# A change to a kernel

A Trainium2 kernel in Tile for eight cores. Each change is traced through the code before it is run; then its result is given, and at the end why.

## The inputs

The reference program's inputs, by name, type and shape, before any split over the cores:

~~~text
x: bfloat16 [1, 48, 48, 768]
L0_conv_qkv_w: bfloat16 [768, 2304]
L0_conv_qkv_b: bfloat16 [2304]
L0_conv_proj_w: bfloat16 [768, 768]
L0_conv_proj_b: bfloat16 [768]
L0_conv_rel_pos_h: bfloat16 [95, 64]
L0_conv_rel_pos_w: bfloat16 [95, 64]
L0_conv_ln1_g: bfloat16 [768]
L0_conv_ln1_b: bfloat16 [768]
L0_conv_ln2_g: bfloat16 [768]
L0_conv_ln2_b: bfloat16 [768]
L0_conv_mlp_w1: bfloat16 [768, 3072]
L0_conv_mlp_b1: bfloat16 [3072]
L0_conv_mlp_w2: bfloat16 [3072, 768]
L0_conv_mlp_b2: bfloat16 [768]
L1_conv_w1: bfloat16 [2, 8, 96, 96]
L1_conv_b1: bfloat16 [2, 8, 96]
L1_conv_w2: bfloat16 [2, 8, 96, 96]
L1_conv_b2: bfloat16 [2, 8, 96]
~~~

## The kernel

This version passes the check below. Lines that stand in the diff are not repeated here, as marked.

~~~python
import numpy as np
import ml_dtypes
# ... lines 3 to 8 stand in the diff
ACTF = mybir.ActivationFunctionType
ALL = ("core_a", "core_b", "hbm")
NTOK, C, HD, NH = 2304, 768, 64, 12
G = [list(range(8))]
LAM = 0.01
def input_shard_spec():
    return {
        "L1_conv_w1": (None, ALL, None, None),
        "L1_conv_b1": (None, ALL, None),
        "L1_conv_w2": (None, ALL, None, None),
        "L1_conv_b2": (None, ALL, None),
    }
def _bf(a):
    return np.ascontiguousarray(np.asarray(a, dtype=np.float64).astype(np.float32)).astype(ml_dtypes.bfloat16)
VBASE = [0, 13, 26, 40]
def _variant(c):
    return min(c // 5, 3)
def _constants():
    out = {}
    out["ident"] = _bf(np.eye(128))
    out["anti"] = _bf(np.eye(95)[::-1])
    k = np.arange(NTOK)
    kh, kw = k // 48, k % 48
    oh = np.zeros((62, NTOK))
    oh[kw, k] = 1.0
    base = np.array([VBASE[_variant(c)] for c in k // 128])
    oh[48 + kh - base, k] = 1.0
    out["onehot"] = _bf(oh)
    s = 1.0 / np.sqrt(48.0)
    w = np.arange(48)
    f = np.arange(25)
    fw = np.exp(-2j * np.pi * np.outer(w, f) / 48) * s
    m = np.zeros((2, 48, 25, 2, 2))
    for h2 in range(2):
        m[h2, :, :, 0, h2] = fw.real
        m[h2, :, :, 1, h2] = fw.imag
    out["dftw"] = _bf(m.reshape(96, 100))
    h = np.array([6 * R + 2 * mm + h2 for mm in range(3) for R in range(8) for h2 in range(2)])
    kh_ = np.arange(48)
    fh = np.exp(-2j * np.pi * np.outer(h, kh_) / 48) * s
    a = np.zeros((2, 48, 2, 2, 48))
    b = np.zeros_like(a)
    for q in range(2):
        a[q, :, 0, q, :] = fh.real
        a[q, :, 1, q, :] = fh.imag
        b[q, :, 0, q, :] = -fh.imag
        b[q, :, 1, q, :] = fh.real
    out["dfth_a"] = _bf(a.reshape(96, 192))
    out["dfth_b"] = _bf(b.reshape(96, 192))
    gh = np.conj(fh).T
    gh = gh.reshape(48, 24, 2)
    a = np.zeros((2, 48, 24, 2, 2, 2))
    b = np.zeros_like(a)
    for q in range(2):
        a[q, :, :, q, 0, :] = gh.real
        a[q, :, :, q, 1, :] = gh.imag
        b[q, :, :, q, 0, :] = -gh.imag
        b[q, :, :, q, 1, :] = gh.real
    out["idfth_a"] = _bf(a.reshape(96, 192))
    out["idfth_b"] = _bf(b.reshape(96, 192))
    al = np.full(25, 2.0)
    al[0] = al[24] = 1.0
    ang = 2 * np.pi * np.outer(f, w) / 48
    gr = al[:, None] * np.cos(ang) * s
    gi = -al[:, None] * np.sin(ang) * s
    gi[0] = 0
    gi[24] = 0
    m = np.zeros((25, 2, 2, 2, 48))
    for h2 in range(2):
        m[:, 0, h2, h2, :] = gr
        m[:, 1, h2, h2, :] = gi
    out["idftw"] = _bf(m.reshape(100, 96))
    return out
def kernel(tc, ins, outs):
    nc = tc.nc
    from contextlib import ExitStack
# ... lines 85 to 94 stand in the diff
    cp = es.enter_context(tc.tile_pool(name="const", bufs=1))
    ps1_pool = tc.tile_pool(name="ps1", bufs=8, space=bass.MemoryType.PSUM)
    ps1 = ps1_pool.__enter__()
    def one(name):
        return ps1.tile([128, 512], F32, tag="one", name=name)
    def load_const(k, eng=nc.gpsimd):
        h = consts[k]
        t = cp.tile(list(h.shape), BF, name="s_" + k)
        eng.dma_start(out=t[:], in_=h[:, :])
        return t
    x = ins["x"][0].rearrange("h w c -> (h w) c")
    wq = ins["L0_conv_qkv_w"].rearrange("(c p) (t h d) -> p c t h d", p=128, t=3, h=NH)
    qb = ins["L0_conv_qkv_b"].rearrange("(t h d o) -> d t h o", t=3, h=NH, o=1)
    xp = es.enter_context(tc.tile_pool(name="xch", bufs=1))
    wa_pool = tc.tile_pool(name="wta", bufs=1)
    wpool = wa_pool.__enter__()
    attn_pool = tc.tile_pool(name="attn", bufs=1, side="right")
    ap = attn_pool.__enter__()
    early_pool = tc.tile_pool(name="early", bufs=1, side="right")
    ep = early_pool.__enter__()
# ... lines 115 to 143 stand in the diff
    nc.vector.memset(mhalf[:], -0.5)
    pwarm = one("pwarm")
# ... lines 146 to 165 stand in the diff
    qraw = ep.tile([128, NTOK], BF, tag="wgq", name="qraw")
    rB = ep.tile([128, NTOK], F32, name="rB")
    V = ap.tile([128, 18, 2, 65], BF, name="V")
    nc.gpsimd.memset(V[:, :, :, 64:65], 1.0)
    def bsl(b):
        return slice(b * BT, (b + 1) * BT)
    rstds, pqs = {}, {}
    def square(b):
        sq = ep.tile([128, 6, BT], BF, name="sq", bufs=2)
        nc.scalar.activation(sq[:, 0:3, :], xT[:, 0:3, bsl(b)], ACTF.Square)
        nc.vector.tensor_tensor(out=sq[:, 3:6, :], in0=xT[:, 3:6, bsl(b)], in1=xT[:, 3:6, bsl(b)], op=ALU.mult)
        return sq
    def vpass(b, sq):
        pv = one("pv")
        pv3 = pv[:, 0:390].rearrange("p (t n) -> p t n", t=3)
        for t in range(3):
            ts = slice(b * BT + t * 128, b * BT + (t + 1) * 128)
            for c in range(6):
                nc.tensor.matmul(pv3[:, t, 0:129], lhsT=xT[:, c, ts], rhs=wc[:, c, 256:385],
                                 start=(c == 0), stop=(c == 5))
        for t in range(3):
            for c in range(6):
                nc.tensor.matmul(pv3[:, t, 129:130], lhsT=sq[:, c, t * 128:(t + 1) * 128], rhs=ones[:, 0:1],
                                 start=(c == 0), stop=(c == 5))
        st = ep.tile([128, 2, 3], F32, name="st", bufs=3)
        nc.vector.tensor_copy(out=st[:], in_=pv3[:, :, 128:130].rearrange("p t s -> p s t"))
        msq = ep.tile([128, 3], F32, name="msq", bufs=3)
        nc.vector.scalar_tensor_tensor(out=msq[:], in0=st[:, 0, :], scalar=-1.0 / C, in1=st[:, 0, :],
                                       op0=ALU.mult, op1=ALU.mult)
        nc.vector.tensor_tensor(out=msq[:], in0=msq[:], in1=st[:, 1, :], op=ALU.add)
# ... lines 196 to 203 stand in the diff
        rstds[b] = rhi
    def qmm(b):
        pq = one("pq")
        for c in range(6):
            nc.tensor.matmul(pq[:, 0:BT], lhsT=wc[:, c, 0:128], rhs=xT[:, c, bsl(b)], start=(c == 0), stop=(c == 5))
        pqs[b] = pq
# ... lines 210 to 216 stand in the diff
        pk = one("pk")
        for c in range(6):
            nc.tensor.matmul(pk[:, 0:BT], lhsT=wc[:, c, 128:256], rhs=xT[:, c, bsl(b)], start=(c == 0), stop=(c == 5))
        for s, K in enumerate((KA, KB)):
            hs = slice(s * 64, (s + 1) * 64)
            nc.vector.scalar_tensor_tensor(out=K[0:64, bsl(b)], in0=pk[hs, 0:BT], scalar=0.125,
                                           in1=rB[hs, bsl(b)], op0=ALU.mult, op1=ALU.mult)
# ... lines 224 to 235 stand in the diff
                for c in range(6):
                    nc.tensor.matmul(pb[0:64, j:j + 1], lhsT=wraw[:, c, 3 + j, :], rhs=b1n[:, c:c + 1],
                                     start=(c == 0), stop=(c == 5))
            nc.vector.tensor_tensor(out=bias[:, 0:1], in0=pb[:, 0:1], in1=qvb[:, 0, :], op=ALU.add)
            nc.vector.tensor_tensor(out=bias[0:64, 1:3], in0=pb[0:64, 1:3], in1=qvb[0:64, 1:3, 0], op=ALU.add)
            prel = one("prel")
            for j in range(2):
# ... lines 243 to 310 stand in the diff
    pbr = wpool.tile([96, 2, 768], BF, name="pbr")
    nc.sync.dma_start(out=pbr[:, 0, :], in_=ins["L0_conv_proj_b"][:].unsqueeze(0).broadcast_to([96, 768]))
    nc.sync.dma_start(out=pbr[:, 1, :], in_=ins["L0_conv_mlp_b2"][:].unsqueeze(0).broadcast_to([96, 768]))
    g2 = cp.tile([128, 6], BF, name="g2")
    nc.sync.dma_start(out=g2[:], in_=ins["L0_conv_ln2_g"].rearrange("(c p) -> p c", p=128))
    b2n = cp.tile([128, 6], BF, name="b2n")
    nc.sync.dma_start(out=b2n[:], in_=ins["L0_conv_ln2_b"].rearrange("(c p) -> p c", p=128))
    g2f = cp.tile([128, 6], F32, name="g2f")
    nc.gpsimd.tensor_copy(out=g2f[:], in_=g2[:])
    b2f = cp.tile([128, 6], F32, name="b2f")
    nc.gpsimd.tensor_copy(out=b2f[:], in_=b2n[:])
    bm1 = cp.tile([128, 24], BF, name="bm1")
# ... lines 323 to 328 stand in the diff
    idfth_a = load_const("idfth_a", nc.sync)
    idfth_b = load_const("idfth_b", nc.sync)
    idftw = load_const("idftw", nc.sync)
    f1 = cp.tile([96, 2, 96], BF, name="f1")
    nc.sync.dma_start(out=f1[:], in_=ins["L1_conv_w1"][:, 0].rearrange("r i o -> i r o"))
    f1n = cp.tile([96, 2, 96], BF, name="f1n")
    nc.gpsimd.tensor_scalar(out=f1n[:, 0, :], in0=f1[:, 1, :], scalar1=-1.0, scalar2=None, op0=ALU.mult)
    nc.gpsimd.tensor_copy(out=f1n[:, 1, :], in_=f1[:, 0, :])
    f2 = cp.tile([97, 2, 96], BF, name="f2")
    nc.sync.dma_start(out=f2[0:96], in_=ins["L1_conv_w2"][:, 0].rearrange("r i o -> i r o"))
    nc.sync.dma_start(out=f2[96:97], in_=ins["L1_conv_b2"][:, 0, :].unsqueeze(0))
    f2n = cp.tile([96, 2, 96], BF, name="f2n")
    nc.gpsimd.tensor_scalar(out=f2n[:, 0, :], in0=f2[0:96, 1, :], scalar1=-1.0, scalar2=None, op0=ALU.mult)
    nc.gpsimd.tensor_copy(out=f2n[:, 1, :], in_=f2[0:96, 0, :])
    fb1 = cp.tile([96, 2, 1], BF, name="fb1")
    for r in range(2):
        nc.sync.dma_start(out=fb1[:, r, :], in_=ins["L1_conv_b1"][r, 0, :].unsqueeze(1))
    fb1f = cp.tile([96, 2], F32, name="fb1f")
    nc.gpsimd.tensor_copy(out=fb1f[:], in_=fb1[:, :, 0])
    OTA = xp.tile([64, 8, 288], BF, name="OTA")
# ... lines 349 to 355 stand in the diff
    ps2_pool = tc.tile_pool(name="ps2", bufs=1, space=bass.MemoryType.PSUM, reuse_waits="tile")
    ps2 = ps2_pool.__enter__()
    def a2a(dst, src):
        with tc.collective(replica_groups=G, shared_outs=[dst], sems=1) as cc:
            (recv,) = cc.sems
            inc = cc.remote_dma_broadcast_einops(dst, src, remote_sem=recv, rearrange="R p S f -> S p R f")
            cc.wait_inc(recv, inc, acquire=[dst])
    slots = [(KA, QA, 6, OTA), (KB, QB, 3, OTB)]
    steps = [(s, qb_, g) for s in range(2) for qb_ in range(slots[s][2]) for g in range(6)]
    Ps, accs = {}, {}
    def scores(i):
        s, qb_, g = steps[i]
        K, Q = slots[s][0:2]
        pS = ps2.tile([128, 3, 512], F32, tag="big", bufs=2, name="pS")
        for j in range(3):
            c = 3 * g + j
            v = _variant(c)
            kk = 126 if v < 3 else 120
            nc.tensor.matmul(pS[:, j, 0:384], lhsT=K[0:kk, c * 128:(c + 1) * 128],
                             rhs=Q[v][0:kk, qb_ * 384:(qb_ + 1) * 384], start=True, stop=True)
        P = ap.tile([128, 3, 384], BF, name="P", bufs=4)
        nc.scalar.activation(P[:], pS[:, :, 0:384], ACTF.Exp)
        Ps[i] = P
    def values(i):
        s, qb_, g = steps[i]
        if g == 0:
            accs[s, qb_] = ps2.tile([128, 512], F32, tag="acc", name="pacc")
        pa3 = accs[s, qb_][:, 0:195].rearrange("p (t n) -> p t n", t=3)
        P = Ps.pop(i)
        for j in range(3):
            c = 3 * g + j
            for t in range(3):
                nc.tensor.matmul(pa3[:, t, :], lhsT=P[:, j, t * 128:(t + 1) * 128], rhs=V[:, c, s, :],
                                 start=(c == 0 and t == 0), stop=(c == 17 and t == 2))
    Os = {}
    def normalize(s, qb_):
        pa3 = accs.pop((s, qb_))[:, 0:195].rearrange("p (t n) -> p t n", t=3)
        rec = ap.tile([128, 3], F32, name="rec", bufs=2)
        nc.vector.reciprocal(out=rec[:], in_=pa3[:, :, 64])
        O = ap.tile([128, 3, 64], BF, name="O", bufs=2)
        nc.vector.tensor_tensor(out=O[:], in0=pa3[:, :, 0:64], in1=rec[:].unsqueeze(2).broadcast_to([128, 3, 64]),
                                op=ALU.mult)
        Os[s, qb_] = O
    def transpose(s, qb_):
        OT = slots[s][3]
        qs = slice(qb_ * 384, (qb_ + 1) * 384)
        O = Os.pop((s, qb_))
        pT = ps2.tile([128, 512], F32, tag="misc", name="pT")
        for t in range(3):
            nc.tensor.matmul(pT[0:64, t * 128:(t + 1) * 128], lhsT=O[:, t, :], rhs=ident[:], start=True, stop=True)
        if s == 0:
            nc.vector.tensor_scalar(out=OT[:].rearrange("p s t -> p (s t)")[:, qs], in0=pT[0:64, 0:384],
                                    scalar1=bias[0:64, 1:2], scalar2=None, op0=ALU.add)
            if qb_ == 5:
                a2a(OA[0:64], OTA[:])
# ... lines 411 to 419 stand in the diff
        for k in range(4):
            nc.tensor.matmul(pp[0:96, 0:384], lhsT=OA[:, 2 * k, m * 96:(m + 1) * 96], rhs=wp[:, k, ns],
# ... lines 422 to 427 stand in the diff
        if 2 <= i < NS + 2:
            values(i - 2)
            if steps[i - 2][2] == 5:
# ... lines 431 to 485 stand in the diff
        for c in range(6):
            nc.tensor.matmul(ph[:, 0:288], lhsT=w1[:, c, k * 128:(k + 1) * 128], rhs=xnT[:, c, :],
                             start=(c == 0), stop=(c == 5))
        nc.scalar.activation(hT[:, k, :], ph[:, 0:288], ACTF.Gelu, bias=bm1f[:, k:k + 1])
        if k < 3:
            nc.gpsimd.tensor_tensor(out=x1[:, k].rearrange("p a b -> p (a b)"),
                                    in0=x1[:, k].rearrange("p a b -> p (a b)"), in1=pbr[:, 1, :], op=ALU.add)
    U = mp.tile([96, 3, 8, 100], BF, name="U")
    for m in range(3):
# ... lines 495 to 515 stand in the diff
        for i in range(2):
            dst = Ut[:, i, :, m * 16:(m + 1) * 16].rearrange("p k (r h) -> p r k h", r=8)
            eng = (nc.scalar.copy if i else nc.vector.tensor_copy) if m == 2 else nc.gpsimd.tensor_copy
            eng(out=dst, in_=src[:, :, :, i, :])
    A = mp.tile([96, 13, 192], BF, name="A")
    O1 = mp.tile([97, 13, 2, 96], BF, name="O1")
    nc.gpsimd.memset(O1[96:97], 1.0)
    D = mp.tile([96, 13, 2, 96], BF, name="D")
    Vs = mp.tile([96, 24, 100], BF, name="Vs")
    Vs5 = Vs[:].rearrange("p a (k x) -> p a k x", k=25)
    Uv5 = U[:].rearrange("p m r (k x) -> p (m r) k x", k=25)
    nlam = cp.tile([128, 1], F32, name="nlam")
    nc.gpsimd.memset(nlam[:], -LAM)
    f1v, f1nv = f1[:].rearrange("p r o -> p (r o)"), f1n[:].rearrange("p r o -> p (r o)")
    f2v, f2nv = f2[:].rearrange("p r o -> p (r o)"), f2n[:].rearrange("p r o -> p (r o)")
    def dims(q):
        return 2 * q, (2 if q < 6 else 1), (96 if q < 6 else 48)
    def sp_m1(q):
        g0, n, rr = dims(q)
        pA = one("pA")
        for i in range(n):
            g = g0 + i
            for r in range(2):
                lhsT = Ut[:, r, 2 * g:min(2 * g + 2, 25), :].rearrange("p k h -> p (k h)")
                nc.tensor.matmul(pA[0:rr, i * 192:(i + 1) * 192], lhsT=lhsT, rhs=f1nv if r else f1v,
                                 start=(r == 0), stop=(r == 1))
        nc.scalar.copy(A[0:rr, g0:g0 + n, :].rearrange("p b o -> p (b o)"), pA[0:rr, 0:192 * n])
    def sp_f2(q):
        g0, n, rr = dims(q)
        pO = one("pO")
        for i in range(n):
            o = pO[0:96, i * 192:(i + 1) * 192]
            nc.tensor.matmul(o, lhsT=A[0:rr, g0 + i, 0:96], rhs=dfth_a[0:rr, :], start=True, stop=False)
            nc.tensor.matmul(o, lhsT=A[0:rr, g0 + i, 96:192], rhs=dfth_b[0:rr, :], start=False, stop=True)
        po = pO[0:96, 0:192 * n].rearrange("p (b r f) -> p b r f", r=2, f=96)
        for r in range(2):
            o1 = O1[0:96, g0:g0 + n, r, :]
            if r == 0 or q % 2:
                nc.scalar.activation(o1, po[:, :, r, :], ACTF.Relu, bias=fb1f[:, r:r + 1])
            else:
                nc.vector.tensor_scalar(out=o1, in0=po[:, :, r, :], scalar1=fb1f[:, r:r + 1], scalar2=0.0,
                                        op0=ALU.add, op1=ALU.max)
    def sp_m2(q):
        g0, n, rr = dims(q)
        pD = one("pD")
        for i in range(n):
            g = g0 + i
            o = pD[0:rr, i * 192:(i + 1) * 192]
            nc.tensor.matmul(o, lhsT=O1[:, g, 0, 0:rr], rhs=f2v, start=True, stop=False)
# ... lines 565 to 577 stand in the diff
    def sp_f3(q):
        g0, n, rr = dims(q)
        pV = one("pV")
        for i in range(n):
            o = pV[0:96, i * 192:(i + 1) * 192]
            nc.tensor.matmul(o, lhsT=D[0:rr, g0 + i, 0, :], rhs=idfth_a[0:rr, :], start=True, stop=False)
            nc.tensor.matmul(o, lhsT=D[0:rr, g0 + i, 1, :], rhs=idfth_b[0:rr, :], start=False, stop=True)
        for i in range(n):
            k0 = 2 * (g0 + i)
            nk = 2 if q < 6 else 1
# ... lines 588 to 627 stand in the diff
~~~

## The check

Each version is built for the chip and then run in the instruction-level simulator with its race detector on. The run must end, and the outputs must be finite and agree with the reference within bounds. A version can fail by a data race, a semaphore race, a deadlock, NaN or inf, wrong values, a read of memory that it has not written, or a refusal by the build. The simulator fills memory that was never written with NaN and refuses most reads of bytes that still belong to an earlier tile. Tile gives a tile its slot at its first write; tiles of one tag take their slots in the order in which the code first writes them, while other ready work may be reordered; a deadlock over slots is found when the kernel is built. The race detector takes semaphore waits and drains, with what follows from them, as order. Queue order serves between TensorE's matmuls and transposes, except in the row-tile case below; on another engine it does not order a compute instruction's write after an earlier compute instruction's read, whatever the distance. It also counts as data races, when nothing orders them, two engines on one PSUM bank and 32-partition quadrant, reads included; two matmuls from different row tiles of one tiling mode into one bank and quadrant; and two Pool instructions in which different Q7 cores both read or both write the same 16 partitions, the cores being counted from each operand's start partition. A wait on an engine's compute instruction covers its earlier compute instructions. Most reads of SBUF or PSUM bytes last written under another tensor's name are refused, padding included.

## Change 1, to the kernel above

~~~diff
--- before.py
+++ after.py
@@ -3,6 +3,8 @@
 import concourse.bass as bass
 import concourse.tile as tile
 from concourse import mybir
+from concourse.libnrt import ArmIdentity
+from concourse.replica_groups import get_dma_mask_from_physical
 BF = mybir.dt.bfloat16
 F32 = mybir.dt.float32
 ALU = mybir.AluOpType
@@ -85,10 +87,9 @@
     with ExitStack() as es:
         _body(es, tc, nc, ins, outs[0])
 def _body(es, tc, nc, ins, out):
-    pid = nc.sync.partition_id()
+    pid = nc.partition_id()
     half = pid % 2
-    qhalf_own = pid // 4
-    pida = nc.scalar.partition_id()
+    pida = pidt = pid
     hA = (pida // 2) * 3 + pida % 2
     hB = (pida // 2) * 3 + 2
     consts = {k: nc.inline_tensor(v, name="c_" + k) for k, v in _constants().items()}
@@ -115,29 +116,42 @@
     NB, BT = 6, 384
     SQC = float(np.sqrt(C))
     xT = ep.tile([128, 6, NTOK], BF, name="xT")
-    for b in range(NB):
-        nc.sync.dma_start_transpose(out=xT[:, :, b * BT:(b + 1) * BT], in_=x[b * BT:(b + 1) * BT, :])
     wraw = ep.tile([128, 6, 6, 64], BF, name="wraw")
     g1 = cp.tile([128, 6], BF, name="g1")
     nc.gpsimd.dma_start(out=g1[:], in_=ins["L0_conv_ln1_g"].rearrange("(c p) -> p c", p=128))
-    for j, (t, hd) in reversed(list(enumerate([(0, hA), (0, hB), (1, hA), (1, hB), (2, hA), (2, hB)]))):
+    def load_x(b):
+        nc.sync.dma_start_transpose(out=xT[:, :, b * BT:(b + 1) * BT], in_=x[b * BT:(b + 1) * BT, :])
+    def load_w(j):
+        t, hd = [(0, hA), (0, hB), (1, hA), (1, hB), (2, hA), (2, hB)][j]
         nc.scalar.dma_start(out=wraw[:, :, j, :], in_=wq[:, :, t, bass.ds(hd, 1), :].squeeze(2))
+    load_w(4)
+    load_w(5)
+    load_x(0)
+    load_w(0)
+    load_w(1)
+    load_x(1)
+    load_w(2)
+    load_w(3)
+    for b in range(2, NB):
+        load_x(b)
     ident = load_const("ident")
-    anti = load_const("anti")
+    anti = load_const("anti", nc.sync)
     b1n = cp.tile([128, 6], BF, name="b1n")
-    nc.gpsimd.dma_start(out=b1n[:], in_=ins["L0_conv_ln1_b"].rearrange("(c p) -> p c", p=128))
+    nc.sync.dma_start(out=b1n[:], in_=ins["L0_conv_ln1_b"].rearrange("(c p) -> p c", p=128))
     relp = ep.tile([95, 2, 64], BF, name="relp")
-    nc.gpsimd.dma_start(out=relp[:, 0, :], in_=ins["L0_conv_rel_pos_h"][:, :])
-    nc.gpsimd.dma_start(out=relp[:, 1, :], in_=ins["L0_conv_rel_pos_w"][:, :])
+    nc.sync.dma_start(out=relp[:, 0, :], in_=ins["L0_conv_rel_pos_h"][:, :])
+    nc.sync.dma_start(out=relp[:, 1, :], in_=ins["L0_conv_rel_pos_w"][:, :])
+    hAs = (pid // 2) * 3 + half
+    hBs = (pid // 2) * 3 + 2
     qvb = cp.tile([128, 3, 1], BF, name="qvb")
-    nc.scalar.dma_start(out=qvb[0:64, 0, :], in_=qb[:, 0, bass.ds(hA, 1), :].squeeze(1))
-    nc.scalar.dma_start(out=qvb[64:128, 0, :], in_=qb[:, 0, bass.ds(hB, 1), :].squeeze(1))
-    nc.scalar.dma_start(out=qvb[0:64, 1, :], in_=qb[:, 2, bass.ds(hA, 1), :].squeeze(1))
-    nc.scalar.dma_start(out=qvb[0:64, 2, :], in_=qb[:, 2, bass.ds(hB, 1), :].squeeze(1))
+    nc.sync.dma_start(out=qvb[0:64, 0, :], in_=qb[:, 0, bass.ds(hAs, 1), :].squeeze(1))
+    nc.sync.dma_start(out=qvb[64:128, 0, :], in_=qb[:, 0, bass.ds(hBs, 1), :].squeeze(1))
+    nc.sync.dma_start(out=qvb[0:64, 1, :], in_=qb[:, 2, bass.ds(hAs, 1), :].squeeze(1))
+    nc.sync.dma_start(out=qvb[0:64, 2, :], in_=qb[:, 2, bass.ds(hBs, 1), :].squeeze(1))
     KA = ap.tile([128, NTOK], BF, name="KA")
     KB = ap.tile([128, NTOK], BF, name="KB")
     for K in (KA, KB):
-        nc.gpsimd.dma_start(out=K[64:126, :], in_=consts["onehot"][:, :])
+        nc.sync.dma_start(out=K[64:126, :], in_=consts["onehot"][:, :])
     ones = cp.tile([128, 512], BF, name="ones")
     nc.vector.memset(ones[:], 1.0)
     mhalf = cp.tile([128, 3], F32, name="mhalf")
@@ -146,20 +160,20 @@
     for _ in range(14):
         nc.tensor.matmul(pwarm[:], lhsT=ones[:, 0:128], rhs=ones[:], start=True, stop=True)
     wg = ep.tile([128, 6 * 384], BF, tag="wgq", name="wg")[:].rearrange("p (c n) -> p c n", c=6)
-    for c in range(6):
-        nc.vector.tensor_scalar(out=wg[:, c, :], in0=wraw[:, c].rearrange("p a d -> p (a d)"),
-                                scalar1=g1[:, c:c + 1], scalar2=None, op0=ALU.mult)
-    pw = one("pw")
-    for c in range(6):
-        nc.tensor.matmul(pw[:, 0:384], lhsT=ones[:, 0:128], rhs=wg[:, c, :], start=(c == 0), stop=(c == 5))
     wc = ep.tile([128, 6, 385], BF, name="wc")
     nc.gpsimd.memset(wc[:, :, 384:385], 1.0)
-    wmean = ep.tile([128, 384], F32, name="wmean")
-    nc.vector.tensor_scalar(out=wmean[:], in0=pw[:, 0:384], scalar1=-SQC / C, scalar2=None, op0=ALU.mult)
-    for j in (2, 0, 1):
+    wr2 = wraw[:].rearrange("p c a d -> p c (a d)")
+    def prep(j):
         js = slice(j * 128, (j + 1) * 128)
+        nc.vector.tensor_tensor(out=wg[:, :, js], in0=wr2[:, :, js],
+                                in1=g1[:].unsqueeze(2).broadcast_to([128, 6, 128]), op=ALU.mult)
+        pw = one("pw")
+        for c in range(6):
+            nc.tensor.matmul(pw[:, 0:128], lhsT=ones[:, 0:128], rhs=wg[:, c, js], start=(c == 0), stop=(c == 5))
+        wmean = ep.tile([128, 128], F32, name="wmean", bufs=2)
+        nc.vector.tensor_scalar(out=wmean[:], in0=pw[:, 0:128], scalar1=-SQC / C, scalar2=None, op0=ALU.mult)
         nc.vector.scalar_tensor_tensor(out=wc[:, :, js], in0=wg[:, :, js], scalar=SQC,
-                                       in1=wmean[:, js].unsqueeze(1).broadcast_to([128, 6, 128]),
+                                       in1=wmean[:].unsqueeze(1).broadcast_to([128, 6, 128]),
                                        op0=ALU.mult, op1=ALU.add)
     QA = [ap.tile([128, NTOK], BF, name=f"QA{v}") for v in range(4)]
     QB = [ap.tile([128, NTOK // 2], BF, name=f"QB{v}") for v in range(4)]
@@ -196,8 +210,8 @@
         nc.vector.tensor_scalar(out=msq[:], in0=msq[:], scalar1=0.0, scalar2=C * 1e-5, op0=ALU.max, op1=ALU.add)
         rstd = ep.tile([128, 3], F32, name="rstd", bufs=3)
         nc.gpsimd.tensor_tensor(out=rstd[:], in0=msq[:], in1=mhalf[:, 0:3], op=ALU.pow)
-        rhi = ep.tile([128, 3, 128], BF, name="rhi", bufs=3)
-        nc.vector.tensor_copy(out=rhi[:], in_=rstd[:].unsqueeze(2).broadcast_to([128, 3, 128]))
+        rhi = ep.tile([128, 3], BF, name="rhi", bufs=3)
+        nc.gpsimd.tensor_copy(out=rhi[:], in_=rstd[:])
         for t in range(3):
             nc.scalar.activation(V[:, b * 3 + t, :, 0:64], pv3[:, t, 0:128].rearrange("p (s d) -> p s d", s=2),
                                  ACTF.Copy, scale=rstd[:, t:t + 1])
@@ -210,7 +224,7 @@
     def qevac(b):
         pr = one("pr")
         for t in range(3):
-            nc.tensor.matmul(pr[:, t * 128:(t + 1) * 128], lhsT=rstds[b][:, t, :], rhs=ident[:], start=True, stop=True)
+            nc.tensor.matmul(pr[:, t * 128:(t + 1) * 128], lhsT=rstds[b][:, t:t + 1].broadcast_to([128, 128]), rhs=ident[:], start=True, stop=True)
         nc.scalar.copy(rB[:, bsl(b)], pr[:, 0:BT])
         nc.vector.tensor_tensor(out=qraw[:, bsl(b)], in0=pqs[b][:, 0:BT], in1=rB[:, bsl(b)], op=ALU.mult)
     def kpass(b):
@@ -224,12 +238,20 @@
     relT = cp.tile([64, 2, 95], BF, name="relT")
     relB = cp.tile([64, 71], BF, name="relB")
     bias = cp.tile([128, 3], F32, name="bias")
+    sqs = {0: square(0)}
+    prep(2)
     for b in range(NB):
-        sq = square(b)
-        vpass(b, sq)
+        if b + 1 < NB:
+            sqs[b + 1] = square(b + 1)
+        vpass(b, sqs.pop(b))
         if b == 0:
+            prep(0)
+            prep(1)
+        else:
+            qmm(b - 1)
+            qevac(b - 1)
+        if b == 2:
             pb = one("pb")
-            wr2 = wraw[:].rearrange("p c a d -> p c (a d)")
             for c in range(6):
                 nc.tensor.matmul(pb[:, 0:1], lhsT=wr2[:, c, 0:128], rhs=b1n[:, c:c + 1], start=(c == 0), stop=(c == 5))
             for j in (1, 2):
@@ -243,68 +265,70 @@
                 nc.tensor.matmul(prel[0:64, j * 128:j * 128 + 95], lhsT=relp[:, j, :], rhs=anti[:], start=True, stop=True)
             nc.vector.tensor_copy(out=relT[:], in_=prel[0:64, 0:256].rearrange("p (a b) -> p a b", a=2)[:, :, 0:95])
             nc.sync.dma_start(out=relB[:], in_=relT[:, 0, bass.ds(24 - half * 24, 71)])
-        if b:
-            qevac(b - 1)
-        qmm(b)
-    kpass_mm0 = None
+    qmm(NB - 1)
+    kpass(0)
     qevac(NB - 1)
     nc.vector.tensor_scalar(out=QA[0][0:64, :], in0=qraw[0:64, :], scalar1=bias[0:64, 0:1], scalar2=None, op0=ALU.add)
     nc.vector.tensor_scalar(out=qraw[64:128, :], in0=qraw[64:128, :], scalar1=bias[64:128, 0:1], scalar2=None, op0=ALU.add)
     nc.sync.dma_start(out=QB[0][0:64, :], in_=qraw[64:128, bass.ds(half * (NTOK // 2), NTOK // 2)])
-    def rel(s, Q, nh):
+    def rel_units(s, Q, nh, bank):
         q3 = Q[0][0:64, :].rearrange("p (h w) -> p h w", w=48)
         rw3 = Q[0][64:112, :].rearrange("p (h w) -> p w h", w=48)
         relh = ap.tile([48, nh, 48], BF, name=f"relh{s}")
-        for i in range(nh // 8):
-            pr = one("pr")
+        wn = 8 if nh == 48 else 16
+        def rows_h(i):
+            pr = bank()
             for k in range(8):
                 hh = i * 8 + k
                 tab = relT[:, 0, 47 - hh:95 - hh] if s == 0 else relB[:, 23 - hh:71 - hh]
                 nc.tensor.matmul(pr[0:48, k * 48:(k + 1) * 48], lhsT=tab, rhs=q3[:, hh, :], start=True, stop=True)
-            nc.scalar.copy(relh[:, i * 8:(i + 1) * 8, :].rearrange("p b w -> p (b w)"), pr[0:48, 0:384])
-        for v in range(4):
-            n = 14 if v < 3 else 8
-            nc.sync.dma_start(out=Q[v][112:112 + n, :],
-                              in_=relh[VBASE[v]:VBASE[v] + n].rearrange("p h w -> p (h w)"))
-        wn = 8 if nh == 48 else 16
-        for i in range(48 // wn):
-            pr = one("pr")
+            eng = nc.scalar.copy if s == 0 else nc.vector.tensor_copy
+            eng(relh[:, i * 8:(i + 1) * 8, :].rearrange("p b w -> p (b w)"), pr[0:48, 0:384])
+        def move_h():
+            for v in range(4):
+                n = 14 if v < 3 else 8
+                nc.sync.dma_start(out=Q[v][112:112 + n, :],
+                                  in_=relh[VBASE[v]:VBASE[v] + n].rearrange("p h w -> p (h w)"))
+        def rows_w(i):
+            pr = bank()
             for k in range(wn):
                 w = i * wn + k
                 nc.tensor.matmul(pr[64:112, k * nh:(k + 1) * nh],
                                  lhsT=relT[:, 1, 47 - w:95 - w], rhs=q3[:, :, w], start=True, stop=True)
-            nc.vector.tensor_copy(out=rw3[:, i * wn:(i + 1) * wn, :],
-                                  in_=pr[64:112, 0:384].rearrange("p (b h) -> p b h", b=wn))
-        nc.vector.tensor_copy(out=Q[1][0:112, :], in_=Q[0][0:112, :])
-        nc.scalar.copy(Q[2][0:112, :], Q[0][0:112, :])
-        nc.gpsimd.tensor_copy(out=Q[3][0:112, :], in_=Q[0][0:112, :])
-    kpass(0)
-    rel(0, QA, 48)
+            eng = nc.scalar.copy if s == 0 and i % 2 else nc.vector.tensor_copy
+            eng(rw3[:, i * wn:(i + 1) * wn, :], pr[64:112, 0:384].rearrange("p (b h) -> p b h", b=wn))
+        def variants():
+            nc.vector.tensor_copy(out=Q[1][0:112, :], in_=Q[0][0:112, :])
+            if s == 0:
+                nc.scalar.copy(Q[2][0:112, :], Q[0][0:112, :])
+                nc.gpsimd.tensor_copy(out=Q[3][0:112, :], in_=Q[0][0:112, :])
+            else:
+                nc.vector.tensor_copy(out=Q[2][0:112, :], in_=Q[0][0:112, :])
+                nc.vector.tensor_copy(out=Q[3][0:112, :], in_=Q[0][0:112, :])
+        units = [lambda i=i: rows_h(i) for i in range(nh // 8)]
+        units += [lambda i=i: rows_w(i) for i in range(48 // wn)]
+        units[nh // 8 - 1] = lambda i=nh // 8 - 1: (rows_h(i), move_h())
+        units.append(variants)
+        return units
     kpass(1)
+    ua = rel_units(0, QA, 48, lambda: one("pr"))
+    for u in ua[0:6]:
+        u()
     kpass(2)
-    rel(1, QB, 24)
+    for u in ua[6:]:
+        u()
     for b in range(3, 6):
         kpass(b)
     ps1_pool.__exit__(None, None, None)
     early_pool.__exit__(None, None, None)
     wb_pool = tc.tile_pool(name="wtb", bufs=1)
     wpb = wb_pool.__enter__()
-    w1 = wpool.tile([128, 6, 3072], BF, name="w1")
-    w1v = ins["L0_conv_mlp_w1"].rearrange("(c p) n -> p c n", p=128)
-    for c in range(6):
-        nc.sync.dma_start(out=w1[:, c, :], in_=w1v[:, c, :])
-    w2 = wpb.tile([128, 24, 768], BF, name="w2")
-    w2v = ins["L0_conv_mlp_w2"].rearrange("(c p) n -> p c n", p=128)
-    for c in range(6):
-        nc.sync.dma_start(out=w2[:, c * 4:(c + 1) * 4, :], in_=w2v[:, c * 4:(c + 1) * 4, :])
-    wp = wpool.tile([128, 6, 768], BF, name="wp")
+    wp = wpool.tile([128, 4, 768], BF, name="wp")
+    wpB = wpool.tile([64, 4, 768], BF, name="wpB")
     wpr = ins["L0_conv_proj_w"]
     for i in range(4):
         nc.sync.dma_start(out=wp[:, i, :], in_=wpr[i * 192:i * 192 + 128, :])
-    for k in range(2):
-        for r in range(2):
-            hd = 6 * k + 3 * r + 2
-            nc.sync.dma_start(out=wp[r * 64:(r + 1) * 64, 4 + k, :], in_=wpr[hd * 64:(hd + 1) * 64, :])
+        nc.sync.dma_start(out=wpB[:, i, :], in_=wpr[i * 192 + 128:(i + 1) * 192, :])
     xo = wpool.tile([96, 3, 768], BF, name="xo")
     for m in range(3):
         nc.sync.dma_start(out=xo[:, m, :], in_=x[bass.ds(pid * 288 + m * 96, 96), :])
@@ -323,6 +347,14 @@
     nc.sync.dma_start(out=bm1[:], in_=ins["L0_conv_mlp_b1"].rearrange("(c p) -> p c", p=128))
     bm1f = cp.tile([128, 24], F32, name="bm1f")
     nc.gpsimd.tensor_copy(out=bm1f[:], in_=bm1[:])
+    w2 = wpool.tile([128, 24, 768], BF, name="w2")
+    w2v = ins["L0_conv_mlp_w2"].rearrange("(c p) n -> p c n", p=128)
+    for c in range(6):
+        nc.sync.dma_start(out=w2[:, c * 4:(c + 1) * 4, :], in_=w2v[:, c * 4:(c + 1) * 4, :])
+    w1 = wpb.tile([128, 6, 3072], BF, name="w1")
+    w1v = ins["L0_conv_mlp_w1"].rearrange("(c p) n -> p c n", p=128)
+    for c in range(6):
+        nc.sync.dma_start(out=w1[:, c, :], in_=w1v[:, c, :])
     dftw = load_const("dftw", nc.sync)
     dfth_a = load_const("dfth_a", nc.sync)
     dfth_b = load_const("dfth_b", nc.sync)
@@ -349,7 +381,6 @@
     OTB = xp.tile([64, 8, 288], BF, name="OTB")
     OA = xp.tile([128, 8, 288], BF, name="OA")
     OB = xp.tile([64, 8, 288], BF, name="OB")
-    OB2 = xp.tile([128, 2, 288], BF, name="OB2")
     xres = xp.tile([96, 3, 768], F32, name="xres")
     for m in range(3):
         nc.gpsimd.tensor_tensor(out=xres[:, m, :], in0=xo[:, m, :], in1=pbr[:, 0, :], op=ALU.add)
@@ -411,9 +442,9 @@
                 nc.sync.dma_start(out=OA[64:128, 0:8:2, :], in_=OA[0:64, 1:8:2, :])
         else:
             o2 = OT[:].rearrange("p (a s) t -> p a (s t)", a=2)
-            for a in range(2):
-                nc.vector.tensor_scalar(out=o2[:, a, qs], in0=pT[0:64, 0:384],
-                                        scalar1=bias[0:64, 2:3], scalar2=None, op0=ALU.add)
+            nc.vector.tensor_scalar(out=o2[:, 0, qs], in0=pT[0:64, 0:384],
+                                    scalar1=bias[0:64, 2:3], scalar2=None, op0=ALU.add)
+            nc.scalar.activation(o2[:, 1, qs], pT[0:64, 0:384], ACTF.Identity, bias=bias[0:64, 2:3])
     def proj_a(m, n):
         ns = slice(n * 384, (n + 1) * 384)
         pp = ps2.tile([128, 512], F32, tag="misc", name="pp")
@@ -422,6 +453,7 @@
                              start=(k == 0), stop=(k == 3))
         nc.vector.tensor_tensor(out=xres[:, m, ns], in0=pp[0:96, 0:384], in1=xres[:, m, ns], op=ALU.add)
     NS = len(steps)
+    ub = rel_units(1, QB, 24, lambda: ps2.tile([128, 512], F32, tag="misc", name="pr"))
     for i in range(NS + 4):
         if i < NS:
             scores(i)
@@ -431,55 +463,68 @@
                 normalize(*steps[i - 2][0:2])
         if 4 <= i and steps[i - 4][2] == 5:
             transpose(*steps[i - 4][0:2])
-        if NS - 6 <= i < NS:
-            j = i - (NS - 6)
+        if i >= 6 and i % 3 == 0 and ub:
+            ub.pop(0)()
+        if NS - 12 <= i < NS and i % 2 == 0:
+            j = (i - (NS - 12)) // 2
             proj_a(j // 2, j % 2)
     ps2_pool.__exit__(None, None, None)
     attn_pool.__exit__(None, None, None)
     a2a(OB[:], OTB[:])
-    ob4 = OB[:].rearrange("p (k a b) t -> p k a b t", k=2, a=2)
-    for a in range(2):
-        nc.sync.dma_start(out=OB2[a * 64:(a + 1) * 64], in_=ob4[:, :, a, bass.ds(qhalf_own, 1), :].squeeze(2))
     ps3 = es.enter_context(tc.tile_pool(name="ps3", bufs=8, space=bass.MemoryType.PSUM, reuse_waits="tile"))
     def one(name):
         return ps3.tile([128, 512], F32, tag="one", name=name)
     mp = es.enter_context(tc.tile_pool(name="mlp", bufs=1, side="right"))
     xnT = mp.tile([128, 6, 288], BF, name="xnT")
     x1 = mp.tile([96, 3, 2, 384], F32, name="x1")
+    qh = pidt // 4
+    pps, xns = {}, {}
     for m in range(3):
-        ms = slice(m * 96, (m + 1) * 96)
+        for n in range(2):
+            pps[m, n] = pp = one("pp")
+            for i in range(4):
+                nc.tensor.matmul(pp[0:96, 0:384],
+                                 lhsT=OB[:, bass.ds(2 * i + qh, 1), m * 96:(m + 1) * 96].squeeze(1),
+                                 rhs=wpB[:, i, n * 384:(n + 1) * 384], start=(i == 0), stop=(i == 3))
+    def ln_stats(m):
         st = mp.tile([96, 2, 6], F32, name="st", bufs=2)
         for n in range(2):
-            pp = one("pp")
-            for k in range(2):
-                nc.tensor.matmul(pp[0:96, 0:384], lhsT=OB2[:, k, ms], rhs=wp[:, 4 + k, n * 384:(n + 1) * 384],
-                                 start=(k == 0), stop=(k == 1))
-            nc.vector.tensor_tensor(out=x1[:, m, n, :], in0=pp[0:96, 0:384], in1=xres[:, m, n * 384:(n + 1) * 384],
-                                    op=ALU.add)
+            nc.vector.tensor_tensor(out=x1[:, m, n, :], in0=pps[m, n][0:96, 0:384],
+                                    in1=xres[:, m, n * 384:(n + 1) * 384], op=ALU.add)
             nc.vector.bn_stats(out=st[:, n, :], in_=x1[:, m, n, :])
-        mv = mp.tile([96, 2], F32, name="mv", bufs=2)
+        mv = mp.tile([96, 2], F32, name="mv", bufs=3)
         nc.vector.bn_aggr(out=mv[:], in_=st[:].rearrange("p a b -> p (a b)"))
-        rs = mp.tile([96, 1], F32, name="rs", bufs=2)
+        rs = mp.tile([96, 1], F32, name="rs", bufs=3)
         nc.vector.tensor_scalar(out=mv[:, 1:2], in0=mv[:, 1:2], scalar1=1e-5, scalar2=None, op0=ALU.add)
         nc.gpsimd.tensor_tensor(out=rs[:], in0=mv[:, 1:2], in1=mhalf[0:96, 0:1], op=ALU.pow)
-        nmr = mp.tile([96, 1], F32, name="nmr", bufs=2)
-        nc.vector.scalar_tensor_tensor(out=nmr[:], in0=mv[:, 0:1], scalar=-1.0, in1=rs[:], op0=ALU.mult, op1=ALU.mult)
-        xn = mp.tile([96, 768], BF, name="xn", bufs=2)
+        nmr = mp.tile([96, 1], F32, name="nmr", bufs=3)
+        nc.gpsimd.tensor_tensor(out=nmr[:], in0=mv[:, 0:1], in1=rs[:], op=ALU.mult)
+        nc.gpsimd.tensor_scalar(out=nmr[:], in0=nmr[:], scalar1=-1.0, scalar2=None, op0=ALU.mult)
+        xn = mp.tile([96, 768], BF, name="xn", bufs=3)
         nc.scalar.activation(xn[:], x1[:, m].rearrange("p a b -> p (a b)"), ACTF.Identity, bias=nmr[:], scale=rs[:])
+        xns[m] = xn
+    def ln_apply(m):
+        ms = slice(m * 96, (m + 1) * 96)
         for n in range(2):
             pt = one("pt")
             for c in range(3):
-                nc.tensor.matmul(pt[:, c * 96:(c + 1) * 96], lhsT=xn[:, (3 * n + c) * 128:(3 * n + c + 1) * 128],
+                nc.tensor.matmul(pt[:, c * 96:(c + 1) * 96], lhsT=xns[m][:, (3 * n + c) * 128:(3 * n + c + 1) * 128],
                                  rhs=ident[0:96, 0:96], start=True, stop=True)
             for c in range(3):
-                cc_ = 3 * n + c
-                if n == 0:
-                    nc.vector.tensor_scalar(out=xnT[:, cc_, ms], in0=pt[:, c * 96:(c + 1) * 96],
-                                            scalar1=g2f[:, cc_:cc_ + 1], scalar2=b2f[:, cc_:cc_ + 1],
+                k = 3 * n + c
+                if (n == 0 and c < 2) or (m == 2 and n == 0):
+                    nc.vector.tensor_scalar(out=xnT[:, k, ms], in0=pt[:, c * 96:(c + 1) * 96],
+                                            scalar1=g2f[:, k:k + 1], scalar2=b2f[:, k:k + 1],
                                             op0=ALU.mult, op1=ALU.add)
                 else:
-                    nc.scalar.activation(xnT[:, cc_, ms], pt[:, c * 96:(c + 1) * 96], ACTF.Identity,
-                                         bias=b2f[:, cc_:cc_ + 1], scale=g2f[:, cc_:cc_ + 1])
+                    nc.scalar.activation(xnT[:, k, ms], pt[:, c * 96:(c + 1) * 96], ACTF.Identity,
+                                         bias=b2f[:, k:k + 1], scale=g2f[:, k:k + 1])
+    ln_stats(0)
+    ln_stats(1)
+    ln_apply(0)
+    ln_stats(2)
+    ln_apply(1)
+    ln_apply(2)
     hT = mp.tile([128, 24, 288], BF, name="hT")
     for k in range(24):
         ph = one("ph")
@@ -495,21 +540,31 @@
         ms = slice(m * 96, (m + 1) * 96)
         x2 = mp.tile([96, 2, 384], BF, name="x2", bufs=2)
         us = mp.tile([96, 8, 100], BF, name="us", bufs=3)
-        p2s = []
+        def wdft(n):
+            pf = one("pf")
+            for s in range(4):
+                nc.tensor.matmul(pf[0:96, s * 100:(s + 1) * 100], lhsT=x2[:, n, s * 96:(s + 1) * 96],
+                                 rhs=dftw[:], start=True, stop=True)
+            eng = nc.vector.tensor_copy if n == 0 else nc.scalar.copy
+            eng(us[:, n * 4:(n + 1) * 4, :].rearrange("p s f -> p (s f)"), pf[0:96, 0:400])
         for n in range(2):
             p2 = one("p2")
             for k in range(24):
                 nc.tensor.matmul(p2[0:96, 0:384], lhsT=hT[:, k, ms], rhs=w2[:, k, n * 384:(n + 1) * 384],
                                  start=(k == 0), stop=(k == 23))
+                if n == 1 and k == 11:
+                    wdft(0)
             nc.vector.tensor_tensor(out=x2[:, n, :], in0=p2[0:96, 0:384], in1=x1[:, m, n, :], op=ALU.add)
-        for n in range(2):
-            pf = one("pf")
-            for s in range(4):
-                nc.tensor.matmul(pf[0:96, s * 100:(s + 1) * 100], lhsT=x2[:, n, s * 96:(s + 1) * 96],
-                                 rhs=dftw[:], start=True, stop=True)
-            eng = nc.vector.tensor_copy if n else nc.scalar.copy
-            eng(us[:, n * 4:(n + 1) * 4, :].rearrange("p s f -> p (s f)"), pf[0:96, 0:400])
+        wdft(1)
         a2a(U[:, m], us[:])
+    wb_pool.__exit__(None, None, None)
+    wa_pool.__exit__(None, None, None)
+    fp = es.enter_context(tc.tile_pool(name="fin", bufs=1))
+    YG = fp.tile([96, 8, 24, 96], BF, name="YG")
+    YO = fp.tile([96, 24, 8, 96], BF, name="YO")
+    pwarm = one("pwarm")
+    for _ in range(12):
+        nc.tensor.matmul(pwarm[:], lhsT=ones[:, 0:128], rhs=ones[:], start=True, stop=True)
     Ut = mp.tile([96, 2, 25, 48], BF, name="Ut")
     for m in range(3):
         src = U[:, m].rearrange("p r (k i h) -> p r k i h", k=25, i=2)
@@ -565,13 +620,13 @@
             nc.tensor.matmul(o, lhsT=O1[0:96, g, 1, 0:rr], rhs=f2nv, start=False, stop=True)
         d = D[0:rr, g0:g0 + n].rearrange("p b r o -> p (b r o)")
         v = pD[0:rr, 0:192 * n]
-        cl = mp.tile([96, 384], F32, name="cl", bufs=3)
+        cl = mp.tile([96, 384], F32, name="cl", bufs=2)
         if q % 2:
             nc.vector.tensor_scalar(out=cl[0:rr, 0:192 * n], in0=v, scalar1=LAM, scalar2=-LAM,
                                     op0=ALU.min, op1=ALU.max)
             nc.vector.tensor_tensor(out=d, in0=v, in1=cl[0:rr, 0:192 * n], op=ALU.subtract)
         else:
-            sp = mp.tile([96, 2, 384], BF, name="sp", bufs=3)
+            sp = mp.tile([96, 2, 384], BF, name="sp", bufs=2)
             nc.scalar.activation(sp[0:rr, 0, 0:192 * n], v, ACTF.Relu, bias=nlam[0:rr])
             nc.scalar.activation(sp[0:rr, 1, 0:192 * n], v, ACTF.Relu, bias=nlam[0:rr], scale=-1.0)
             nc.vector.tensor_tensor(out=d, in0=sp[0:rr, 0, 0:192 * n], in1=sp[0:rr, 1, 0:192 * n], op=ALU.subtract)
@@ -588,40 +643,52 @@
             o = pV[0:96, i * 192:(i + 1) * 192].rearrange("p (a k x) -> p a k x", a=24, k=2)
             nc.vector.tensor_tensor(out=Vs5[:, :, k0:k0 + nk, :], in0=o[:, :, 0:nk, :],
                                     in1=Uv5[:, :, k0:k0 + nk, :], op=ALU.add)
-    for t in range(7 + 3):
-        for d_, fn in enumerate((sp_m1, sp_f2, sp_m2, sp_f3)):
-            if 0 <= t - d_ < 7:
-                fn(t - d_)
+    LAG = (0, 2, 4, 6)
+    for t in range(7 + LAG[3]):
+        for lag, fn in zip(LAG, (sp_m1, sp_f2, sp_m2, sp_f3)):
+            if 0 <= t - lag < 7:
+                fn(t - lag)
     E = mp.tile([100, 24, 96], BF, name="E")
     Y = mp.tile([96, 24, 96], BF, name="Y")
-    for b in range(6):
+    def to_freq_rows(b):
         pE = one("pE")
         for i in range(4):
             nc.tensor.matmul(pE[0:100, i * 96:(i + 1) * 96], lhsT=Vs[:, b * 4 + i, :],
                              rhs=ident[0:96, 0:96], start=True, stop=True)
-        (nc.scalar.copy if b % 2 else nc.vector.tensor_copy)(
-            E[:, b * 4:(b + 1) * 4, :].rearrange("p b f -> p (b f)"), pE[0:100, 0:384])
-    for b in range(6):
+        nc.vector.tensor_copy(out=E[:, b * 4:(b + 1) * 4, :].rearrange("p b f -> p (b f)"), in_=pE[0:100, 0:384])
+    def to_tokens(b):
         pY = one("pY")
         nc.tensor.matmul(pY[0:96, 0:384], lhsT=idftw[:],
                          rhs=E[:, b * 4:(b + 1) * 4, :].rearrange("p a f -> p (a f)"), start=True, stop=True)
-        (nc.vector.tensor_copy if b % 2 else nc.scalar.copy)(
-            Y[:, b * 4:(b + 1) * 4, :].rearrange("p b f -> p (b f)"), pY[0:96, 0:384])
-    wb_pool.__exit__(None, None, None)
-    wa_pool.__exit__(None, None, None)
-    fp = es.enter_context(tc.tile_pool(name="fin", bufs=1))
-    YG = fp.tile([96, 8, 24, 96], BF, name="YG")
-    ygf = YG[:].rearrange("p r a f -> p r (a f)")
-    yf = Y[:].rearrange("p a f -> p (a f)")
-    with tc.collective(replica_groups=G, shared_outs=[ygf], sems=1) as cc:
-        (recv,) = cc.sems
-        inc = cc.remote_dma_broadcast_einops(ygf, yf, remote_sem=recv, repeat="R p f -> S p R f")
-        cc.wait_inc(recv, inc, acquire=[ygf])
-    YO = fp.tile([96, 24, 8, 96], BF, name="YO")
+        nc.scalar.copy(Y[:, b * 4:(b + 1) * 4, :].rearrange("p b f -> p (b f)"), pY[0:96, 0:384])
+    to_freq_rows(0)
+    for b in range(6):
+        if b < 5:
+            to_freq_rows(b + 1)
+        to_tokens(b)
     outv = out[0].rearrange("h w c -> (h w) c").rearrange("(r m p) c -> p m r c", r=8, m=3)
-    for m in range(3):
-        for i in range(2):
-            a0 = m * 8 + i * 4
-            nc.vector.tensor_copy(out=YO[:, a0:a0 + 4], in_=YG[:, :, a0:a0 + 4, :].rearrange("p r a f -> p a r f"))
-            nc.sync.dma_start(out=outv[:, m, i * 4:(i + 1) * 4, :],
-                              in_=YO[:, a0:a0 + 4].rearrange("p a r f -> p a (r f)"))
+    chips = {ArmIdentity(k, n=128).logical: ArmIdentity(k, n=128).pa for k in range(128)}
+    with tc.collective(replica_groups=G, shared_outs=[YG[:]], sems=6) as cc:
+        for arm in tc.SwitchCoreId([mybir.EngineType.Pool], n=128):
+            rank = arm.logical % 8
+            if rank:
+                to = chips[arm.logical - rank]
+                mask = get_dma_mask_from_physical(arm.pa.phys, to.phys)
+                for b in range(6):
+                    bs = slice(b * 4, (b + 1) * 4)
+                    cc.remote_dma(YG[:, rank, bs, :].rearrange("p a f -> p (a f)"),
+                                  Y[:, bs, :].rearrange("p a f -> p (a f)"), remote_sem=cc.sems[b],
+                                  pid=to.pnc, routing_id=to.rid, dma_engine_mask=mask)
+            else:
+                cc.wait_entry_barrier(synchronizes=[])
+                for b in range(6):
+                    total = sum(get_dma_mask_from_physical(chips[arm.logical + r].phys, arm.pa.phys).bit_count()
+                                for r in range(1, 8))
+                    cc.wait_inc(cc.sems[b], total, acquire=[YG[:, 1:8, b * 4:(b + 1) * 4, :]])
+    with tc.If(pid == 0):
+        for b in range(6):
+            bs = slice(b * 4, (b + 1) * 4)
+            nc.scalar.copy(YO[:, bs, 0, :], Y[:, bs, :])
+            nc.vector.tensor_copy(out=YO[:, bs, 1:8, :], in_=YG[:, 1:8, bs, :].rearrange("p r a f -> p a r f"))
+            nc.sync.dma_start(out=outv[:, b // 2, (b % 2) * 4:(b % 2 + 1) * 4, :],
+                              in_=YO[:, bs].rearrange("p a r f -> p a (r f)"))
~~~

### Trace

1. The hunks, in order.
 - Imports of `ArmIdentity` and `get_dma_mask_from_physical`. `pid = nc.partition_id()` now feeds every engine.
 - Loads: `load_x`/`load_w` are interleaved on sync and scalar, and several small loads move to sync.
 - Weight prep: `prep(j)` per 128 columns, `wmean` [128,128] with two buffers.
 - `rhi` becomes [128,3], and `qevac` broadcasts it as the stationary operand.
 - First loop: `square` runs one ahead, `qmm`/`qevac` lag by one, the bias block moves to b == 2.
 - `rel` becomes `rel_units`; the QB units run in the attention loop on tag "misc".
 - Weights: `wp` shrinks, `wpB` is new, `w2` goes to `wpool` and `w1` to `wpb`. `OB2` goes.
 - `transpose` splits its copy over DVE and ACT; `proj_a` starts at NS-12.
 - `ln_stats`/`ln_apply`, `wdft` inside the p2 loop, `fp` opened early, `cl`/`sp` at two buffers, LAG.
 - The last gather becomes sends to rank 0 on six semaphores; the output is written under `tc.If(pid == 0)`.

2. Does the first phase still fit? With 32-byte padding:
 - cp: 6048.
 - xp: four of 4608 plus `xres` 9216, 27648.
 - wa: w2 36864, wp 6144, wpB 6144, xo 4608, pbr 3072, 56832.
 - attn: V 4704, K 9216, QA 18432, QB 9216, relh 6912, P 9216, rec 64, O 768, 58528.
 - early: xT 27648, wraw 4608, relp 256, wgq 4608, wc 4640, wmean 1024, rB 9216, sq 9216, four small tags 384, 61600.

 The sum is 210656 bytes. The Trainium skill gives about 208 KiB usable, so about 2,200 remain.

3. Does the MLP phase fit?
 - cp, xp, wa and wb (36864) make 127392.
 - mp: xnT 3456, x1 9216, st 128, mv/rs/nmr 288, xn 4608, hT 13824, U 4800, x2 3072, us 4800, Ut 4800, A/O1/D 14976, Vs 4800, cl 3072, sp 3072, E and Y 9216, 84128.

 The total is 211520, leaving about 1,300. The cut of `cl` and `sp` to two buffers pays for the rest. Later, `fp` holds 73728 bytes where wa and wb held 93696.

4. `wg` and `qraw` share the single slot "wgq". `qraw` is first written in `qevac(0)`, which now runs at b = 1. The last reads of `wg` are in `prep(1)` at b = 0, so the order of first writes leaves no cycle.

5. Is `wc` whole before its reads? `prep(2)` fills 256:384 before `vpass(0)`, and the memset fills column 384. `prep(0)` and `prep(1)` precede `qmm(0)` at b = 1 and every `kpass`. In `prep`, g1 broadcast as [128,6,128] matches `wg[:, :, js]`.

6. `sq` has two buffers: squares 0 and 1 precede `vpass(0)`, and `square(2)` at b = 1 takes the slot of square 0, which `vpass(0)` has read. `rhi` of b is read one trip later, with three buffers. The stationary `rstds[b][:, t:t+1].broadcast_to([128, 128])` has column step 0; the Trainium skill's fast weight load admits steps from -1,023 to 1,024. Each output column m then receives rstd of token n through `ident`, as before.

7. `rel_units(0, ...)` gives 6 + 6 + 1 units. `ua[0:6]` ends with `rows_h(5), move_h()`; `ua[6:]` does the `rows_w` units, then `variants`. For QB there are 3 + 3 + 1 = 7 units, popped at i = 6, 9, ..., 24. The first `scores` on QB is step 36, so all of QB is written by then, and `bias`, `relT` and `relB` come from b == 2.

8. Can "misc" with one buffer lock up? ps2 has 6 + 1 + 1 = 8 banks. Each `pr`, `pT` or `pp` is written and evacuated before the next is written; at i = 9 `transpose(0,0)` precedes the unit. Each evacuation waits only on its own matmuls and earlier data, so no cycle forms. `proj_a` runs at i = 42, 44, ..., 52, after `a2a(OA[0:64], OTA[:])` at i = 39.

9. In `transpose`, DVE and ACT both read bank `pT`, which would be a PSUM collision if unordered. Both reads name one tile, and Tile orders any same-bank pair of two engines within a tensor. The same closes the split over `pt` in `ln_apply`.

10. `OB` by `2 * i + qh`: the old slot was 4k + 2a + b with b = pid // 4, and i = 2k + a gives the same slot. The old head 6k + 3a + 2 equals 3i + 2, whose rows are i*192+128 to (i+1)*192, what `wpB[:, i]` loads. Both operands cover partitions 0 to 63. Six `pp` tiles leave two of eight banks for the first `pt` pair; the next pair can reuse banks read by `ln_stats(0)`.

11. `ln_stats` writes `nmr` by two GpSimd operations that all start at partition 0, so each Q7 core rereads its own partitions; both operands are SBUF. `xn` has three buffers for three held tiles.

12. `wdft(0)` sits at k == 11 of the n = 1 group, after `x2[:, 0]` is written, and `pf` is another bank, so its start flag cannot clear the bits of `p2`. LAG runs t = 0 to 12, reaching q = 6 in `sp_f3` at 12. `pwarm` is never read.

13. Final exchange: `YG` takes bytes of the freed weight pools. Could a peer write before rank 0 has finished with `w2`? `shared_outs=[YG[:]]` puts YG under the collective's entry handshake, and rank 0, which sends nothing, takes it through `cc.wait_entry_barrier`. That `remote_dma` itself waits for it stands in no printed line.

14. Semaphores: block b uses `cc.sems[b]` alone. Seven senders each raise it by their mask's bits, and rank 0 waits for the sum over r = 1..7 of the same function with the same argument order. Only the full set meets the wait, so no partial arrival passes, provided one send adds one per mask bit.

15. Rank 0 reads only `YG[:, 1:8]` and takes its own block from `Y`; slot 0 of YG stays unwritten and unread. `YO[:, bs]` is filled by ACT (0) and DVE (1:8) before its DMA. Six blocks cover m = b // 2 and both halves.

16. Cores 1 to 7 no longer write `out`. If the check reads every core's copy, unwritten NaN appears. The printed lines do not say which copy is compared, so this remains a risk and not a finding.

17. No certain fault was found. The riskiest new access is the remote write into YG with its hand-counted increments; `cc.wait_inc(cc.sems[b], total, acquire=[YG[:, 1:8, b * 4:(b + 1) * 4, :]])` closes it. The version is expected to pass, with doubt left on the collective calls and the output written by one core.

Verdict before the run: it passes the check (chance of passing: 70 in 100).

### Result

The version passed the check.

## Why change 1 passed

A near version read memory that it had not written, or went out of bounds:

~~~text
concourse.bass_interp.WorkerFailure: Worker process crashed during simulation: 3 (exit code 1), 4 (exit code 1), 5 (exit code 1), 7 (exit code 1), 8 (exit code 1)
Worker 3 raised RuntimeError: Attempt to read data for sbuf tensor YG_2496 (id: 195) accessed memory that's potentially conflicting with
- wp_834 (line 328, id: 68)
- wpB_835 (line 329, id: 69)
- xo_844 (line 334, id: 70)
~~~

From that version to this one:

~~~diff
--- before.py
+++ after.py
@@ -88,9 +88,7 @@
         _body(es, tc, nc, ins, outs[0])
 def _body(es, tc, nc, ins, out):
-    pid = nc.sync.partition_id()
+    pid = nc.partition_id()
     half = pid % 2
-    qhalf_own = pid // 4
-    pida = nc.scalar.partition_id()
-    pidt = nc.tensor.partition_id()
+    pida = pidt = pid
     hA = (pida // 2) * 3 + pida % 2
     hB = (pida // 2) * 3 + 2
@@ -688,8 +686,9 @@
                                 for r in range(1, 8))
                     cc.wait_inc(cc.sems[b], total, acquire=[YG[:, 1:8, b * 4:(b + 1) * 4, :]])
-    for b in range(6):
-        bs = slice(b * 4, (b + 1) * 4)
-        nc.scalar.copy(YO[:, bs, 0, :], Y[:, bs, :])
-        nc.vector.tensor_copy(out=YO[:, bs, 1:8, :], in_=YG[:, 1:8, bs, :].rearrange("p r a f -> p a r f"))
-        nc.sync.dma_start(out=outv[:, b // 2, (b % 2) * 4:(b % 2 + 1) * 4, :],
-                          in_=YO[:, bs].rearrange("p a r f -> p a (r f)"))
+    with tc.If(pid == 0):
+        for b in range(6):
+            bs = slice(b * 4, (b + 1) * 4)
+            nc.scalar.copy(YO[:, bs, 0, :], Y[:, bs, :])
+            nc.vector.tensor_copy(out=YO[:, bs, 1:8, :], in_=YG[:, 1:8, bs, :].rearrange("p r a f -> p a r f"))
+            nc.sync.dma_start(out=outv[:, b // 2, (b % 2) * 4:(b % 2 + 1) * 4, :],
+                              in_=YO[:, bs].rearrange("p a r f -> p a (r f)"))
~~~

The weakest place is the readout of `YG`. Only rank 0 receives: each sender's `cc.remote_dma(YG[:, rank, bs, :]...` goes to `chips[arm.logical - rank]`, so on cores 1 to 7 nothing ever writes `YG`. Its bytes there come from the weight pools closed just before.

The near version ran the six-block readout on every core. The message says a read of `YG_2496` hit memory "potentially conflicting with" `wp_834`, `wpB_835` and `xo_844`. The read is `in_=YG[:, 1:8, bs, :]` in the DVE copy, the only line that reads `YG`. The rule is the check's: most reads of bytes last written under another tensor's name are refused.

`cc.wait_inc(..., acquire=[...])` cannot protect those cores. It only declares a count, and its counts stand in the rank-0 arm. The other cores' totals are padded up, so after the join their read goes ahead with nothing landed.

`with tc.If(pid == 0):` keeps that read on the receiving core. The branch spans ACT, DVE and sync work, and `pid = nc.partition_id()` replaces the sync-only value. On rank 0, `YG[:, 1:8]` waits for all seven senders, and slot 0 is taken from `Y`.

The trace in hindsight. The forecast was right, but the decisive line, only listed in step 1, was not named as what guards `YG`. Step 17 says of the riskiest access that `cc.wait_inc` "closes it"; that covers rank 0 only, and `with tc.If(pid == 0):` is what stops seven cores from reading unwritten `YG`. Step 15 limits the read to rank 0 without naming the danger elsewhere, and step 16 treats that restriction only as a risk.

The result settles step 16: outputs left unwritten on cores 1 to 7 did not fail the check. It also bears out the collective calls doubted in steps 13 and 14, which rested on unprinted behaviour of the sends. The byte totals in steps 2 and 3 (210656 and 211520), the 7 units in step 7 and the trips in step 8 recount correctly. Step 6 has a harmless slip: column m of the stationary operand gives output partition m, not output column m, and there column n holds rstd of token n.

To carry over. When an all-core gather becomes sends to one rank, check that every read of the receive buffer runs only on that rank, unless the other cores have written the buffer themselves: elsewhere its bytes were never written or still hold an earlier tile, and a count declared in the receiver's arm does not guard them.
